# First raw-engine version of the fused embedding gather, two-layer feature-crossing network and dense tower, software-pipelined over 32 tiles

A Trainium2 kernel in raw Bass, reviewed for correctness before it was run.

## The reference

~~~python
import numpy as np
import jax
import jax.numpy as jnp
def _softmax(x, axis=-1):
    return jax.nn.softmax(x, axis=axis)
def _gelu(x):
    return jax.nn.gelu(x, approximate=True)
def _silu(x):
    return jax.nn.silu(x)
def _sigmoid(x):
    return jax.nn.sigmoid(x)
def _layernorm(x, axis=-1, eps=1e-05):
    m = jnp.mean(x, axis=axis, keepdims=True)
    v = jnp.var(x, axis=axis, keepdims=True)
    return (x - m) / jnp.sqrt(v + eps)
def _scatter_add(tgt, idx, src, axis=0):
    return tgt.at[idx].add(src)
def _segment_sum(src, seg, n):
    return jax.ops.segment_sum(src, seg, n)
kernel_name = 'mk_dlrm_tower_d1_rec_r8_e8b203'
def setup_inputs(seed: int=0):
    np.random.seed(seed)
    _w = jnp.asarray
    def _rec_inputs():
        import jax
        import jax.numpy as jnp
        _tk = jax.random.key(seed)
        dense_ctx = jax.random.normal(jax.random.fold_in(_tk, 190), (512, 16), jnp.float32)
        ids = jnp.stack([jax.random.randint(jax.random.fold_in(_tk, 200 + f), (512,), 0, v, jnp.int32) for f, v in enumerate([1250, 125000, 125000, 1000, 125000, 1000, 12500, 1000, 1250, 12500, 1250, 125000, 1250, 1000, 12500, 1000, 1250, 1000, 1250, 1250, 1250, 1000, 12500, 125000, 1000, 12500, 1000, 125000, 1000, 1000, 1250, 12500, 12500, 12500, 1250, 12500, 12500, 1000, 1250, 12500, 1250, 1250, 1250, 1000, 1250, 12500, 12500, 1250])], axis=1)
        tbl_0 = 0.05 * jax.random.normal(jax.random.fold_in(_tk, 500 + 0), (1250, 32), jnp.float32)
        tbl_1 = 0.05 * jax.random.normal(jax.random.fold_in(_tk, 500 + 1), (125000, 32), jnp.float32)
        tbl_2 = 0.05 * jax.random.normal(jax.random.fold_in(_tk, 500 + 2), (125000, 32), jnp.float32)
        tbl_3 = 0.05 * jax.random.normal(jax.random.fold_in(_tk, 500 + 3), (1000, 32), jnp.float32)
        tbl_4 = 0.05 * jax.random.normal(jax.random.fold_in(_tk, 500 + 4), (125000, 32), jnp.float32)
        tbl_5 = 0.05 * jax.random.normal(jax.random.fold_in(_tk, 500 + 5), (1000, 32), jnp.float32)
        tbl_6 = 0.05 * jax.random.normal(jax.random.fold_in(_tk, 500 + 6), (12500, 32), jnp.float32)
        tbl_7 = 0.05 * jax.random.normal(jax.random.fold_in(_tk, 500 + 7), (1000, 32), jnp.float32)
        tbl_8 = 0.05 * jax.random.normal(jax.random.fold_in(_tk, 500 + 8), (1250, 32), jnp.float32)
        tbl_9 = 0.05 * jax.random.normal(jax.random.fold_in(_tk, 500 + 9), (12500, 32), jnp.float32)
        tbl_10 = 0.05 * jax.random.normal(jax.random.fold_in(_tk, 500 + 10), (1250, 32), jnp.float32)
        tbl_11 = 0.05 * jax.random.normal(jax.random.fold_in(_tk, 500 + 11), (125000, 32), jnp.float32)
        tbl_12 = 0.05 * jax.random.normal(jax.random.fold_in(_tk, 500 + 12), (1250, 32), jnp.float32)
        tbl_13 = 0.05 * jax.random.normal(jax.random.fold_in(_tk, 500 + 13), (1000, 32), jnp.float32)
        tbl_14 = 0.05 * jax.random.normal(jax.random.fold_in(_tk, 500 + 14), (12500, 32), jnp.float32)
        tbl_15 = 0.05 * jax.random.normal(jax.random.fold_in(_tk, 500 + 15), (1000, 32), jnp.float32)
        tbl_16 = 0.05 * jax.random.normal(jax.random.fold_in(_tk, 500 + 16), (1250, 32), jnp.float32)
        tbl_17 = 0.05 * jax.random.normal(jax.random.fold_in(_tk, 500 + 17), (1000, 32), jnp.float32)
        tbl_18 = 0.05 * jax.random.normal(jax.random.fold_in(_tk, 500 + 18), (1250, 32), jnp.float32)
        tbl_19 = 0.05 * jax.random.normal(jax.random.fold_in(_tk, 500 + 19), (1250, 32), jnp.float32)
        tbl_20 = 0.05 * jax.random.normal(jax.random.fold_in(_tk, 500 + 20), (1250, 32), jnp.float32)
        tbl_21 = 0.05 * jax.random.normal(jax.random.fold_in(_tk, 500 + 21), (1000, 32), jnp.float32)
        tbl_22 = 0.05 * jax.random.normal(jax.random.fold_in(_tk, 500 + 22), (12500, 32), jnp.float32)
        tbl_23 = 0.05 * jax.random.normal(jax.random.fold_in(_tk, 500 + 23), (125000, 32), jnp.float32)
        tbl_24 = 0.05 * jax.random.normal(jax.random.fold_in(_tk, 500 + 24), (1000, 32), jnp.float32)
        tbl_25 = 0.05 * jax.random.normal(jax.random.fold_in(_tk, 500 + 25), (12500, 32), jnp.float32)
        tbl_26 = 0.05 * jax.random.normal(jax.random.fold_in(_tk, 500 + 26), (1000, 32), jnp.float32)
        tbl_27 = 0.05 * jax.random.normal(jax.random.fold_in(_tk, 500 + 27), (125000, 32), jnp.float32)
        tbl_28 = 0.05 * jax.random.normal(jax.random.fold_in(_tk, 500 + 28), (1000, 32), jnp.float32)
        tbl_29 = 0.05 * jax.random.normal(jax.random.fold_in(_tk, 500 + 29), (1000, 32), jnp.float32)
        tbl_30 = 0.05 * jax.random.normal(jax.random.fold_in(_tk, 500 + 30), (1250, 32), jnp.float32)
        tbl_31 = 0.05 * jax.random.normal(jax.random.fold_in(_tk, 500 + 31), (12500, 32), jnp.float32)
        tbl_32 = 0.05 * jax.random.normal(jax.random.fold_in(_tk, 500 + 32), (12500, 32), jnp.float32)
        tbl_33 = 0.05 * jax.random.normal(jax.random.fold_in(_tk, 500 + 33), (12500, 32), jnp.float32)
        tbl_34 = 0.05 * jax.random.normal(jax.random.fold_in(_tk, 500 + 34), (1250, 32), jnp.float32)
        tbl_35 = 0.05 * jax.random.normal(jax.random.fold_in(_tk, 500 + 35), (12500, 32), jnp.float32)
        tbl_36 = 0.05 * jax.random.normal(jax.random.fold_in(_tk, 500 + 36), (12500, 32), jnp.float32)
        tbl_37 = 0.05 * jax.random.normal(jax.random.fold_in(_tk, 500 + 37), (1000, 32), jnp.float32)
        tbl_38 = 0.05 * jax.random.normal(jax.random.fold_in(_tk, 500 + 38), (1250, 32), jnp.float32)
        tbl_39 = 0.05 * jax.random.normal(jax.random.fold_in(_tk, 500 + 39), (12500, 32), jnp.float32)
        tbl_40 = 0.05 * jax.random.normal(jax.random.fold_in(_tk, 500 + 40), (1250, 32), jnp.float32)
        tbl_41 = 0.05 * jax.random.normal(jax.random.fold_in(_tk, 500 + 41), (1250, 32), jnp.float32)
        tbl_42 = 0.05 * jax.random.normal(jax.random.fold_in(_tk, 500 + 42), (1250, 32), jnp.float32)
        tbl_43 = 0.05 * jax.random.normal(jax.random.fold_in(_tk, 500 + 43), (1000, 32), jnp.float32)
        tbl_44 = 0.05 * jax.random.normal(jax.random.fold_in(_tk, 500 + 44), (1250, 32), jnp.float32)
        tbl_45 = 0.05 * jax.random.normal(jax.random.fold_in(_tk, 500 + 45), (12500, 32), jnp.float32)
        tbl_46 = 0.05 * jax.random.normal(jax.random.fold_in(_tk, 500 + 46), (12500, 32), jnp.float32)
        tbl_47 = 0.05 * jax.random.normal(jax.random.fold_in(_tk, 500 + 47), (1250, 32), jnp.float32)
        _rk = jax.random.fold_in(_tk, 7)
        W_top1 = 0.0693375 * jax.random.normal(jax.random.fold_in(_tk, 801), (208, 512), jnp.float32)
        W_top2 = 0.0441942 * jax.random.normal(jax.random.fold_in(_tk, 802), (512, 256), jnp.float32)
        W_top3 = 0.0625 * jax.random.normal(jax.random.fold_in(_tk, 803), (256, 1), jnp.float32)
        b_top1 = jnp.zeros((512,), jnp.float32)
        b_top2 = jnp.zeros((256,), jnp.float32)
        return (dense_ctx, ids, tbl_0, tbl_1, tbl_2, tbl_3, tbl_4, tbl_5, tbl_6, tbl_7, tbl_8, tbl_9, tbl_10, tbl_11, tbl_12, tbl_13, tbl_14, tbl_15, tbl_16, tbl_17, tbl_18, tbl_19, tbl_20, tbl_21, tbl_22, tbl_23, tbl_24, tbl_25, tbl_26, tbl_27, tbl_28, tbl_29, tbl_30, tbl_31, tbl_32, tbl_33, tbl_34, tbl_35, tbl_36, tbl_37, tbl_38, tbl_39, tbl_40, tbl_41, tbl_42, tbl_43, tbl_44, tbl_45, tbl_46, tbl_47, W_top1, b_top1, W_top2, b_top2, W_top3)
    dense_ctx, ids, tbl_0, tbl_1, tbl_2, tbl_3, tbl_4, tbl_5, tbl_6, tbl_7, tbl_8, tbl_9, tbl_10, tbl_11, tbl_12, tbl_13, tbl_14, tbl_15, tbl_16, tbl_17, tbl_18, tbl_19, tbl_20, tbl_21, tbl_22, tbl_23, tbl_24, tbl_25, tbl_26, tbl_27, tbl_28, tbl_29, tbl_30, tbl_31, tbl_32, tbl_33, tbl_34, tbl_35, tbl_36, tbl_37, tbl_38, tbl_39, tbl_40, tbl_41, tbl_42, tbl_43, tbl_44, tbl_45, tbl_46, tbl_47, W_top1, b_top1, W_top2, b_top2, W_top3 = _rec_inputs()
    def _L0_rec_setup():
        import jax, jax.numpy as jnp
        import numpy as np
        B, F, K, C = (256, 48, 32, 128)
        key = jax.random.key(seed)
        k0, k1, k2 = jax.random.split(key, 3)
        x = jax.random.normal(k0, (B, F, K), dtype=jnp.float32)
        W0 = jax.random.normal(k1, (F * F, C), dtype=jnp.float32) * 0.02
        b0 = jnp.zeros((C,), dtype=jnp.float32)
        W1 = jax.random.normal(k2, (F * (C // 2), C), dtype=jnp.float32) * 0.02
        b1 = jnp.zeros((C,), dtype=jnp.float32)
        return {'x': x, 'W0': W0, 'b0': b0, 'W1': W1, 'b1': b1}
    _L0_rec_all = _L0_rec_setup()
    _L0_rec_in = {k: v for k, v in _L0_rec_all.items() if k in ('W0', 'b0', 'W1', 'b1')}
    del _L0_rec_all
    return {'dense_ctx': dense_ctx, 'ids': ids, 'tbl_0': tbl_0, 'tbl_1': tbl_1, 'tbl_2': tbl_2, 'tbl_3': tbl_3, 'tbl_4': tbl_4, 'tbl_5': tbl_5, 'tbl_6': tbl_6, 'tbl_7': tbl_7, 'tbl_8': tbl_8, 'tbl_9': tbl_9, 'tbl_10': tbl_10, 'tbl_11': tbl_11, 'tbl_12': tbl_12, 'tbl_13': tbl_13, 'tbl_14': tbl_14, 'tbl_15': tbl_15, 'tbl_16': tbl_16, 'tbl_17': tbl_17, 'tbl_18': tbl_18, 'tbl_19': tbl_19, 'tbl_20': tbl_20, 'tbl_21': tbl_21, 'tbl_22': tbl_22, 'tbl_23': tbl_23, 'tbl_24': tbl_24, 'tbl_25': tbl_25, 'tbl_26': tbl_26, 'tbl_27': tbl_27, 'tbl_28': tbl_28, 'tbl_29': tbl_29, 'tbl_30': tbl_30, 'tbl_31': tbl_31, 'tbl_32': tbl_32, 'tbl_33': tbl_33, 'tbl_34': tbl_34, 'tbl_35': tbl_35, 'tbl_36': tbl_36, 'tbl_37': tbl_37, 'tbl_38': tbl_38, 'tbl_39': tbl_39, 'tbl_40': tbl_40, 'tbl_41': tbl_41, 'tbl_42': tbl_42, 'tbl_43': tbl_43, 'tbl_44': tbl_44, 'tbl_45': tbl_45, 'tbl_46': tbl_46, 'tbl_47': tbl_47, 'W_top1': W_top1, 'b_top1': b_top1, 'W_top2': W_top2, 'b_top2': b_top2, 'W_top3': W_top3, 'L0_rec_W0': _L0_rec_in['W0'], 'L0_rec_b0': _L0_rec_in['b0'], 'L0_rec_W1': _L0_rec_in['W1'], 'L0_rec_b1': _L0_rec_in['b1']}
def reference(dense_ctx, ids, tbl_0, tbl_1, tbl_2, tbl_3, tbl_4, tbl_5, tbl_6, tbl_7, tbl_8, tbl_9, tbl_10, tbl_11, tbl_12, tbl_13, tbl_14, tbl_15, tbl_16, tbl_17, tbl_18, tbl_19, tbl_20, tbl_21, tbl_22, tbl_23, tbl_24, tbl_25, tbl_26, tbl_27, tbl_28, tbl_29, tbl_30, tbl_31, tbl_32, tbl_33, tbl_34, tbl_35, tbl_36, tbl_37, tbl_38, tbl_39, tbl_40, tbl_41, tbl_42, tbl_43, tbl_44, tbl_45, tbl_46, tbl_47, W_top1, b_top1, W_top2, b_top2, W_top3, L0_rec_W0, L0_rec_b0, L0_rec_W1, L0_rec_b1):
    import jax
    import jax.numpy as jnp
    def _L0_rec_ref(x, W0, b0, W1, b1):
        import jax, jax.numpy as jnp
        import numpy as np
        B, F, K, C = (256, 48, 32, 128)
        x0 = jnp.transpose(x, (0, 2, 1))
        xk = x0
        results = []
        for i, (W, b) in enumerate(((W0, b0), (W1, b1))):
            fv = xk.shape[2]
            cross = jnp.einsum('bkf,bkg->bkfg', x0, xk).reshape(x.shape[0], K, F * fv)
            z = jax.nn.relu(jnp.einsum('bkc,cd->bkd', cross, W) + b)
            if i != 1:
                xk, direct = jnp.split(z, 2, axis=2)
            else:
                direct = z
            results.append(direct)
        out = jnp.concatenate(results, axis=2).sum(axis=1)
        return out
    e = jnp.stack([tbl_0[ids[:, 0]], tbl_1[ids[:, 1]], tbl_2[ids[:, 2]], tbl_3[ids[:, 3]], tbl_4[ids[:, 4]], tbl_5[ids[:, 5]], tbl_6[ids[:, 6]], tbl_7[ids[:, 7]], tbl_8[ids[:, 8]], tbl_9[ids[:, 9]], tbl_10[ids[:, 10]], tbl_11[ids[:, 11]], tbl_12[ids[:, 12]], tbl_13[ids[:, 13]], tbl_14[ids[:, 14]], tbl_15[ids[:, 15]], tbl_16[ids[:, 16]], tbl_17[ids[:, 17]], tbl_18[ids[:, 18]], tbl_19[ids[:, 19]], tbl_20[ids[:, 20]], tbl_21[ids[:, 21]], tbl_22[ids[:, 22]], tbl_23[ids[:, 23]], tbl_24[ids[:, 24]], tbl_25[ids[:, 25]], tbl_26[ids[:, 26]], tbl_27[ids[:, 27]], tbl_28[ids[:, 28]], tbl_29[ids[:, 29]], tbl_30[ids[:, 30]], tbl_31[ids[:, 31]], tbl_32[ids[:, 32]], tbl_33[ids[:, 33]], tbl_34[ids[:, 34]], tbl_35[ids[:, 35]], tbl_36[ids[:, 36]], tbl_37[ids[:, 37]], tbl_38[ids[:, 38]], tbl_39[ids[:, 39]], tbl_40[ids[:, 40]], tbl_41[ids[:, 41]], tbl_42[ids[:, 42]], tbl_43[ids[:, 43]], tbl_44[ids[:, 44]], tbl_45[ids[:, 45]], tbl_46[ids[:, 46]], tbl_47[ids[:, 47]]], axis=1)
    z = _L0_rec_ref(e, L0_rec_W0, L0_rec_b0, L0_rec_W1, L0_rec_b1)
    z = z.reshape(z.shape[0], -1)
    h = jnp.concatenate([z, dense_ctx], axis=1)
    h = jnp.maximum(h @ W_top1 + b_top1, 0.0)
    h = jnp.maximum(h @ W_top2 + b_top2, 0.0)
    y = h @ W_top3
    return y
_drawn_inputs = setup_inputs
def setup_inputs(seed=0):
    import zlib
    import numpy as np
    out = dict(_drawn_inputs(seed))
    spreads = {'b_top1': (0.0, 2.0),
     'b_top2': (0.0, 0.749),
     'L0_rec_b0': (0.0, 0.1),
     'L0_rec_b1': (0.0, 0.319)}
    factors = {'tbl_0': 8.0,
     'tbl_1': 8.0,
     'tbl_2': 8.0,
     'tbl_3': 8.0,
     'tbl_4': 8.0,
     'tbl_5': 8.0,
     'tbl_6': 8.0,
     'tbl_7': 8.0,
     'tbl_8': 8.0,
     'tbl_9': 8.0,
     'tbl_10': 8.0,
     'tbl_11': 8.0,
     'tbl_12': 8.0,
     'tbl_13': 8.0,
     'tbl_14': 8.0,
     'tbl_15': 8.0,
     'tbl_16': 8.0,
     'tbl_17': 8.0,
     'tbl_18': 8.0,
     'tbl_19': 8.0,
     'tbl_20': 8.0,
     'tbl_21': 8.0,
     'tbl_22': 8.0,
     'tbl_23': 8.0,
     'tbl_24': 8.0,
     'tbl_25': 8.0,
     'tbl_26': 8.0,
     'tbl_27': 8.0,
     'tbl_28': 8.0,
     'tbl_29': 8.0,
     'tbl_30': 8.0,
     'tbl_31': 8.0,
     'tbl_32': 8.0,
     'tbl_33': 8.0,
     'tbl_34': 8.0,
     'tbl_35': 8.0,
     'tbl_36': 8.0,
     'tbl_37': 8.0,
     'tbl_38': 8.0,
     'tbl_39': 8.0,
     'tbl_40': 8.0,
     'tbl_41': 8.0,
     'tbl_42': 8.0,
     'tbl_43': 8.0,
     'tbl_44': 8.0,
     'tbl_45': 8.0,
     'tbl_46': 8.0,
     'tbl_47': 8.0,
     'L0_rec_W0': 7.539,
     'L0_rec_W1': 4.924,
     'dense_ctx': 4.539}
    for name, (base, spread) in spreads.items():
        noise = np.random.default_rng([zlib.crc32(name.encode()), seed]).standard_normal(out[name].shape)
        drawn = base * np.exp(spread * noise) if base else spread * noise
        out[name] = jnp.asarray(drawn.astype(out[name].dtype))
    for name, factor in factors.items():
        out[name] = (out[name] * factor).astype(out[name].dtype)
    return out
~~~

## The kernel

A first version; none has passed the check yet.

The kernel gathers 48 embedding tables and forms the pairwise feature products in 16x8 blocks, using 0/1 selection matmuls for the replicated left and right factors. It contracts the products with the cross weights in split float32r (high and low parts) or native fp32. Layer 0 folds the symmetric weights together, so only 6 of its 9 block pairs are computed. Layer 1 of tile s-1 runs in the same step as layer 0 of tile s, with the five engines kept in order by hand-placed semaphores, and a three-layer dense tower follows.

~~~python
import numpy as np
from contextlib import ExitStack
import concourse.bass as bass
from concourse import mybir
F32 = mybir.dt.float32
F32R = mybir.dt.float32r
I32 = mybir.dt.int32
ALU = mybir.AluOpType
ACT = mybir.ActivationFunctionType
AX = mybir.AxisListType
B, F, K, C = 512, 48, 32, 128
HID = C // 2
DENSE = 16
N1, N2 = 512, 256
P = 128
NBLK = B // P
KT = 4
COLS = KT * P
TILES = B * K // COLS
U, V = 8, 16
NA = F // U
NBX, NBY = F // V, HID // V
PAIRS = [(0, b, i) for b in range(NBX) for i in range(b + 1)] + \
        [(1, b, i) for b in range(NBY) for i in range(NA // 2)]
NP = len(PAIRS)
NP0 = sum(1 for p in PAIRS if p[0] == 0)
NP1 = NP - NP0
GROUP = [b if l == 0 else NBX + b for l, b, i in PAIRS]
NG = NBX + NBY
FIRST = [GROUP.index(g) for g in range(NG)]
LAST = [NP - 1 - GROUP[::-1].index(g) for g in range(NG)]
KIND = "PDPNPDPDPNPDPDPNPD"
assert len(KIND) == NP
SPLIT = [j for j in range(NP) if KIND[j] != "N"]
NATIVE = [j for j in range(NP) if KIND[j] == "N"]
RING = NP0
assert NP0 % RING == 0 and NP1 % RING == 0
LEAD = 5
GATHERS_PER_STEP = 7
def pair_index(s, j):
    if isinstance(s, int):
        if s == 0:
            return j
        if s == TILES:
            return NP * s - NP1 + j - NP0
    return s * NP + (j - NP1)
def count(kinds, s, j):
    n0 = sum(1 for x in range(NP0) if KIND[x] in kinds)
    n1 = sum(1 for x in range(NP0, NP) if KIND[x] in kinds)
    here = sum(1 for x in range(j + 1) if KIND[x] in kinds)
    if isinstance(s, int):
        if s == 0:
            return here
        if s == TILES:
            here -= n0
    return s * (n0 + n1) + (here - n1)
def group_index(s, g):
    if isinstance(s, int):
        if s == 0:
            return g
        if s == TILES:
            return NG * s - NBY + g - NBX
    return s * NG + (g - NBY)
def group_bank(s, par, g):
    if isinstance(s, int):
        return group_index(s, g) % 2
    return (par * NG + g - NBY) % 2
def present(s, j):
    if isinstance(s, int):
        return 0 <= s <= TILES and not (s == 0 and j >= NP0) and not (s == TILES and j < NP0)
    return True
def steps(engine, step):
    for s in (-1, 0, 1, 2):
        step(s, s // 2, s % 2)
    with engine.Fori(0, (TILES - 4) // 2) as i:
        step(i * 2 + 3, i + 1, 1)
        step(i * 2 + 4, i + 2, 0)
    for s in (TILES - 1, TILES):
        step(s, s // 2, s % 2)
def has(s, lo, hi):
    return not isinstance(s, int) or lo <= s <= hi
def build(nc, ids, dense, tables, w0, b0, w1, b1, wt1, bt1, wt2, bt2, wt3, out):
    with ExitStack() as ctx:
        def sb(name, shape, dt):
            return ctx.enter_context(nc.sbuf_tensor(name, shape, dt))
        def pb(name, shape, dt):
            return ctx.enter_context(nc.psum_tensor(name, shape, dt))
        def sem(name):
            return ctx.enter_context(nc.semaphore(name))
        idx = sb("idx", [P, NBLK, F], I32)
        rows = sb("rows", [P, F, NBLK * K], F32)
        rows_t = sb("rows_t", [P, KT, P], F32)
        ident = sb("ident", [P, P], F32)
        pick = sb("pick", [P, NA + NBY, P], F32R)
        xs = sb("xs", [P, COLS], F32R)
        left = sb("left", [P, 2, NA, COLS], F32)
        y = sb("y", [P, 2, COLS], F32)
        ys = sb("ys", [P, 2, COLS], F32R)
        z = sb("z", [P, 2, COLS], F32)
        prod = sb("prod", [P, RING, 2, COLS], F32)
        prod_hi = sb("prod_hi", [P, RING, 2, COLS], F32R)
        prod_lo = sb("prod_lo", [P, RING, 2, COLS], F32R)
        w_full = sb("w_full", [P, max(1, len(NATIVE)), 2, C], F32)
        w_hi = sb("w_hi", [P, len(SPLIT), 2, C], F32R)
        w_lo = sb("w_lo", [P, len(SPLIT), 2, C], F32R)
        sums0 = sb("sums0", [P, TILES // 2, P], F32)
        sums1 = sb("sums1", [P, TILES // 2, P], F32)
        bias0 = sb("bias0", [P, 1], F32)
        bias1 = sb("bias1", [P, 1], F32)
        top1 = sb("top1", [P, 2, N1], F32)
        top2 = sb("top2", [P, N1 // P, N2], F32)
        top3 = sb("top3", [P, N2 // P], F32)
        tbias1 = sb("tbias1", [P, N1 // P], F32)
        tbias2 = sb("tbias2", [P, N2 // P], F32)
        dense_in = sb("dense_in", [P, NBLK, DENSE], F32)
        h_in = sb("h_in", [P, 2, B], F32)
        h1 = left[:, 0, 0:N1 // P, :]
        h2 = left[:, 1, 0:N2 // P, :]
        y_out = z[0:1, 0, :]
        pick_f = sums1[:, 0:NA + NBY, :]
        w0_fg = prod[:, 0:3].rearrange("p r e c -> p (r e c)")[:, 0:NA * NBX * C] \
            .rearrange("p (a b c) -> p a b c", a=NA, b=NBX)
        w0_gf = prod[:, 3:6].rearrange("p r e c -> p (r e c)")[:, 0:NA * NBX * C] \
            .rearrange("p (a b c) -> p a b c", a=NA, b=NBX)
        w1_fh = left[:, 0].rearrange("p a c -> p (a c)").rearrange("p (a b c) -> p a b c", a=NA, b=NBY)
        def weight(j):
            layer, b, i = PAIRS[j]
            return (w0_fg, w1_fh)[layer][:, 2 * i:2 * i + 2, b, :]
        acc0 = pb("acc0", [P, COLS], F32)
        acc1 = pb("acc1", [P, COLS], F32)
        right = pb("right", [P, 2, COLS], F32)
        stage = pb("stage", [P, 2, COLS], F32)
        prod_ps = pb("prod_ps", [P, 2, COLS], F32)
        ids_in = sem("ids_in")
        gathered = [sem(f"gathered{m}") for m in range(NBLK)]
        w_in = sem("w_in")
        small_in = sem("small_in")
        dense_inn = sem("dense_inn")
        consts = sem("consts")
        picks = sem("picks")
        pad0 = sem("pad0")
        w_sum = sem("w_sum")
        w_his = sem("w_his")
        w_los = sem("w_los")
        dense_t = sem("dense_t")
        dense_c = sem("dense_c")
        zeroed = sem("zeroed")
        tile_in = sem("tile_in")
        rows_t_ready = sem("rows_t_ready")
        transposed = sem("transposed")
        x_hi = sem("x_hi")
        x_lo = sem("x_lo")
        left_made = sem("left_made")
        left_ready = sem("left_ready")
        right_ready = sem("right_ready")
        multiplied = sem("multiplied")
        hi_ready = sem("hi_ready")
        lo_by_dve = sem("lo_by_dve")
        lo_by_pool = sem("lo_by_pool")
        contracted = sem("contracted")
        y_ready = sem("y_ready")
        y_hi = sem("y_hi")
        y_lo = sem("y_lo")
        z_ready = sem("z_ready")
        summed0 = sem("summed0")
        summed1 = sem("summed1")
        h_ready = sem("h_ready")
        top_mm = sem("top_mm")
        top_act = sem("top_act")
        stored = sem("stored")
        block = ctx.enter_context(nc.Block())
        W_DMAS = U * (2 * NBX + NBY)
        def load_weight(engine, dst, src, u, b):
            engine.dma_start(dst[V * u:V * (u + 1), :, b, :], src[u, b]).then_inc(w_in, 16)
        @block.sync
        def _(sp):
            sp.dma_start(idx[:], ids.rearrange("(m p) f -> p m f", p=P)).then_inc(ids_in, 16)
            for u in range(U):
                for b in range(NBX):
                    load_weight(sp, w0_fg, w0.rearrange("(a u b v) c -> u b v a c", a=NA, u=U, b=NBX), u, b)
                    load_weight(sp, w0_gf, w0.rearrange("(b v a u) c -> u b v a c", b=NBX, v=V, a=NA), u, b)
            sp.dma_start(bias0[:], b0.rearrange("(p o) -> p o", o=1)).then_inc(small_in, 16)
            sp.dma_start(bias1[:], b1.rearrange("(p o) -> p o", o=1)).then_inc(small_in, 16)
            sp.dma_start(tbias1[:], bt1.rearrange("(p n) -> p n", p=P)).then_inc(small_in, 16)
            sp.dma_start(tbias2[:], bt2.rearrange("(p n) -> p n", p=P)).then_inc(small_in, 16)
            sp.dma_start(top3[:], wt3.rearrange("(p n) o -> p (n o)", p=P)).then_inc(small_in, 16)
            sp.dma_start(top2[:], wt2.rearrange("(p n) c -> p n c", p=P)).then_inc(small_in, 16)
            sp.dma_start(top1[:, 1, :], wt1[HID:HID + P, :]).then_inc(small_in, 16)
            sp.dma_start(dense_in[:], dense.rearrange("(m p) d -> p m d", p=P)).then_inc(dense_inn, 16)
            sp.wait_ge(zeroed, 1)
            sp.dma_start(top1[HID:P, 0, :], wt1[0:HID, :]).then_inc(small_in, 16)
            sp.dma_start(top1[0:DENSE, 0, :], wt1[HID + P:HID + P + DENSE, :]).then_inc(small_in, 16)
            sp.wait_ge(top_act, 3)
            sp.dma_start(out.rearrange("b o -> o b"), y_out).then_inc(stored, 16)
            sp.wait_ge(stored, 16)
        @block.gpsimd
        def _(pool):
            def gather(m, f):
                nc.gpsimd.indirect_dma_start(
                    rows[:, f, m * K:(m + 1) * K], None, tables[f],
                    bass.IndirectOffsetOnAxis(ap=idx[:, m, f:f + 1], axis=0)).then_inc(gathered[m], 16)
            pool.wait_ge(ids_in, 16)
            for f in range(F // 2):
                gather(0, f)
            nc.gpsimd.memset(ident[:], 0.0).then_inc(consts, 1)
            nc.gpsimd.memset(pick_f[:], 0.0).then_inc(consts, 1)
            pool.wait_ge(consts, 2)
            nc.gpsimd.affine_select(out=ident[:], in_=ident[:], compare_op=ALU.not_equal, fill=1.0, base=0,
                                    pattern=[[-1, P]], channel_multiplier=1).then_inc(consts, 1)
            lefts = pick_f[:, 0:NA, :].rearrange("p a (u v) -> p a u v", u=U)
            rights = pick_f[:, NA:NA + NBY, :].rearrange("p b (u v) -> p b u v", u=U)
            n = 3
            for base in (0, -HID):
                nc.gpsimd.affine_select(out=lefts, in_=lefts, compare_op=ALU.not_equal, fill=1.0, base=base,
                                        pattern=[[-U, NA], [-1, U], [0, V]], channel_multiplier=1) \
                    .then_inc(consts, 1)
                nc.gpsimd.affine_select(out=rights, in_=rights, compare_op=ALU.not_equal, fill=1.0, base=base,
                                        pattern=[[-V, NBY], [0, U], [-1, V]], channel_multiplier=1) \
                    .then_inc(consts, 1)
                n += 2
                pool.wait_ge(consts, n)
            for f in range(F // 2, F):
                gather(0, f)
            def step(s, gathers=()):
                pairs = [j for j in range(NP) if KIND[j] == "P" and present(s, j)]
                gathers = list(gathers)
                for j in pairs:
                    for m, f in gathers[:1]:
                        gather(m, f)
                    gathers = gathers[1:]
                    pool.wait_ge(hi_ready, count("DP", s, j))
                    nc.gpsimd.tensor_tensor(prod_lo[:, j % RING], prod[:, j % RING],
                                            prod_hi[:, j % RING].bitcast(F32), ALU.subtract) \
                        .then_inc(lo_by_pool, 1)
                for m, f in gathers:
                    gather(m, f)
            def admit():
                pool.sem_inc(tile_in, 1)
            pool.wait_ge(gathered[0], 16 * F)
            for t in range(P // (KT * NBLK)):
                admit()
            tiles_per_block = TILES // NBLK
            queue = [(m, f) for m in range(1, NBLK) for f in range(F)]
            last_gather_step = (NBLK - 1) * tiles_per_block
            for s in range(last_gather_step):
                m = s // tiles_per_block + 1
                mine = [q for q in queue if q[0] == m][:GATHERS_PER_STEP]
                queue = [q for q in queue if q not in mine]
                step(s, mine)
                if s % tiles_per_block == tiles_per_block - 2:
                    pool.wait_ge(gathered[m], 16 * F)
                    for t in range(tiles_per_block):
                        admit()
            assert not queue
            with pool.Fori(last_gather_step, TILES) as s:
                step(s)
            step(TILES)
        @block.tensor
        def _(pe):
            pe.wait_ge(consts, 3)
            pe.wait_ge(dense_inn, 16)
            for m in range(NBLK):
                last = nc.tensor.transpose(acc0[0:DENSE, m * P:(m + 1) * P], dense_in[:, m, :], ident[:])
            last.then_inc(dense_t, 1)
            pe.wait_ge(picks, 1)
            pe.wait_ge(w_his, 1)
            pe.wait_ge(w_los, 1)
            pe.wait_ge(dense_c, 1)
            def transpose(t, par):
                pe.wait_ge(rows_t_ready, t + 1)
                if has(t, 1, TILES):
                    pe.wait_ge(left_ready, t * NA - 1)
                for k in range(KT):
                    last = nc.tensor.transpose(stage[:, par, k * P:(k + 1) * P], rows_t[:, k, :], ident[:])
                last.then_inc(transposed, 1)
            def make_left(t, par, a):
                if a == 0:
                    pe.wait_ge(x_hi, t + 1)
                    pe.wait_ge(x_lo, t + 1)
                if a >= 2 or (a == 0 and has(t, 1, TILES)):
                    pe.wait_ge(left_ready, t * NA + a - (0 if a == 0 else 1))
                nc.tensor.matmul(stage[:, (par + 1 + a) % 2, :], pick[:, a, :], xs[:], start=True, stop=True) \
                    .then_inc(left_made, 1)
            def make_right(s, par, g):
                n = group_index(s, g)
                if not isinstance(n, int) or n >= 2:
                    if g >= 2:
                        done = pair_index(s, LAST[g - 2]) + 1
                        if isinstance(s, int) and s == TILES and g - 2 < NBX:
                            done = pair_index(s - 1, LAST[NG - 2 + (g - NBX)]) + 1
                    else:
                        done = pair_index(s - 1, LAST[g - 2 + NG]) + 1
                    if isinstance(s, int) and s == 1 and g < 2:
                        done = LAST[NBX - 2 + g] + 1
                    pe.wait_ge(multiplied, done)
                if g == NBX:
                    pe.wait_ge(y_hi, s)
                    pe.wait_ge(y_lo, s)
                src = xs[:] if g < NBX else ys[:, (par + 1) % 2, :]
                b = g if g < NBX else g - NBX
                nc.tensor.matmul(right[:, group_bank(s, par, g), :], pick[:, NA + b, :], src,
                                 start=True, stop=True).then_inc(right_ready, 1)
            def contract(s, j):
                layer = PAIRS[j][0]
                acc = (acc0, acc1)[layer][:]
                lo_j, hi_j = (0, NP0 - 1) if layer == 0 else (NP0, NP - 1)
                if j == 0 and has(s, 1, TILES):
                    pe.wait_ge(y_hi, s)
                if j == NP0 and has(s, 2, TILES):
                    pe.wait_ge(z_ready, s - 1)
                slot = j % RING
                if KIND[j] == "N":
                    pe.wait_ge(multiplied, pair_index(s, j) + 1)
                    n = NATIVE.index(j)
                    for e in range(2):
                        last = nc.tensor.matmul(acc, w_full[:, n, e, :], prod[:, slot, e, :],
                                                start=(j == lo_j and e == 0), stop=(j == hi_j and e == 1))
                else:
                    n = SPLIT.index(j)
                    pe.wait_ge(hi_ready, count("DP", s, j))
                    for e in range(2):
                        nc.tensor.matmul(acc, w_hi[:, n, e, :], prod_hi[:, slot, e, :],
                                         start=(j == lo_j and e == 0), stop=False)
                        nc.tensor.matmul(acc, w_lo[:, n, e, :], prod_hi[:, slot, e, :], start=False, stop=False)
                    if KIND[j] == "D":
                        pe.wait_ge(lo_by_dve, count("D", s, j))
                    else:
                        pe.wait_ge(lo_by_pool, count("P", s, j))
                    for e in range(2):
                        last = nc.tensor.matmul(acc, w_hi[:, n, e, :], prod_lo[:, slot, e, :],
                                                start=False, stop=(j == hi_j and e == 1))
                last.then_inc(contracted, 1)
            AT_TRANSPOSE = 7
            AT_LEFT = [11, 11, 13, 13, 15, 15]
            def step(s, half, par):
                for j in range(NP):
                    if has(s, -1, TILES - 2 + 1 - 0) and (not isinstance(s, int) or s + 1 < TILES):
                        if j == AT_TRANSPOSE:
                            transpose(s + 1, 1 - par)
                        for a in range(NA):
                            if AT_LEFT[a] == j:
                                make_left(s + 1, 1 - par, a)
                    for g in range(NG):
                        at = FIRST[g] - LEAD
                        if at < 0 and at + NP == j and (not isinstance(s, int) or -1 <= s < TILES - 1):
                            if g < NBX:
                                make_right(s + 1, 1 - par, g)
                        if at == j and g >= NBX and has(s, 1, TILES):
                            make_right(s, par, g)
                    if present(s, j):
                        contract(s, j)
            steps(pe, step)
            pe.wait_ge(small_in, 16 * 9)
            pe.wait_ge(h_ready, 3)
            banks = [acc0[:], acc1[:], stage[:, 0, :], stage[:, 1, :]]
            for n in range(N1 // P):
                for c in range(2):
                    last = nc.tensor.matmul(banks[n], top1[:, c, :].rearrange("p (m n) -> p n m", m=P)[:, n, :], h_in[:, c, :],
                                            start=(c == 0), stop=(c == 1))
            last.then_inc(top_mm, 1)
            pe.wait_ge(top_act, 1)
            for n in range(N2 // P):
                for c in range(N1 // P):
                    last = nc.tensor.matmul(right[:, n, :], top2[:, c, :].rearrange("p (m n) -> p n m", m=P)[:, n, :], h1[:, c, :],
                                            start=(c == 0), stop=(c == N1 // P - 1))
            last.then_inc(top_mm, 1)
            pe.wait_ge(top_act, 2)
            for c in range(N2 // P):
                last = nc.tensor.matmul(prod_ps[0:1, 0, :], top3[:, c:c + 1], h2[:, c, :],
                                        start=(c == 0), stop=(c == N2 // P - 1))
            last.then_inc(top_mm, 1)
        @block.vector
        def _(dve):
            nc.vector.memset(rows_t[:], 0.0).then_inc(pad0, 1)
            nc.vector.memset(top1[:, 0, :], 0.0)
            nc.vector.memset(h_in[:, 0, :], 0.0).then_inc(zeroed, 1)
            dve.wait_ge(consts, 7)
            nc.vector.tensor_copy(pick[:], pick_f[:]).then_inc(picks, 1)
            dve.wait_ge(zeroed, 1)
            dve.wait_ge(dense_t, 1)
            nc.vector.tensor_copy(h_in[0:DENSE, 0, :], acc0[0:DENSE, :]).then_inc(dense_c, 1)
            dve.wait_ge(w_in, 16 * W_DMAS)
            for b in range(1, NBX):
                last = nc.vector.tensor_tensor(w0_fg[:, 0:2 * b, b, :], w0_fg[:, 0:2 * b, b, :],
                                               w0_gf[:, 0:2 * b, b, :], ALU.add)
            last.then_inc(w_sum, 1)
            dve.wait_ge(w_his, 1)
            for n, j in enumerate(SPLIT):
                last = nc.vector.tensor_tensor(w_lo[:, n], weight(j), w_hi[:, n].bitcast(F32), ALU.subtract)
            last.then_inc(w_los, 1)
            def low_x(t, par):
                dve.wait_ge(x_hi, t + 1)
                nc.vector.tensor_tensor(xs[HID:P, :], stage[0:HID, par, :], xs[0:HID, :].bitcast(F32),
                                        ALU.subtract).then_inc(x_lo, 1)
            def low_y(s, par):
                dve.wait_ge(y_hi, s + 1)
                nc.vector.tensor_tensor(ys[HID:P, par, :], y[0:HID, par, :], ys[0:HID, par, :].bitcast(F32),
                                        ALU.subtract).then_inc(y_lo, 1)
            def multiply(s, par, j):
                layer, b, i = PAIRS[j]
                g = GROUP[j]
                q = pair_index(s, j)
                if j == FIRST[g]:
                    dve.wait_ge(right_ready, group_index(s, g) + 1)
                if layer == 0 and i == b:
                    dve.wait_ge(left_ready, s * NA + 2 * i + 2)
                if not isinstance(q, int) or q >= RING:
                    dve.wait_ge(contracted, q - RING + 1)
                t_par = par if layer == 0 else 1 - par
                dst = prod[:, j % RING]
                if KIND[j] == "D":
                    dst = prod_ps[:]
                    n = count("D", s, j)
                    if not isinstance(n, int) or n >= 2:
                        dve.wait_ge(lo_by_dve, n - 1)
                nc.vector.tensor_tensor(dst, right[:, group_bank(s, par, g), :].unsqueeze(1)
                                        .broadcast_to([P, 2, COLS]), left[:, t_par, 2 * i:2 * i + 2, :],
                                        ALU.mult).then_inc(multiplied, 1)
            def low(s, j):
                dve.wait_ge(hi_ready, count("DP", s, j))
                nc.vector.tensor_tensor(prod_lo[:, j % RING], prod_ps[:],
                                        prod_hi[:, j % RING].bitcast(F32), ALU.subtract).then_inc(lo_by_dve, 1)
            def sum_over_k(src, dst):
                return nc.vector.tensor_reduce(dst, src.rearrange("p t (k b) -> p b (t k)", k=KT), AX.X, ALU.add)
            def sum0(s, half):
                dve.wait_ge(y_ready, s)
                sum_over_k(y[HID:P], sums0[HID:P, bass.ds(half - 1, 1), :].rearrange("p o b -> p (o b)")) \
                    .then_inc(summed0, 1)
            def sum1(s, half):
                dve.wait_ge(z_ready, s - 1)
                sum_over_k(z[:], sums1[:, bass.ds(half - 1, 1), :].rearrange("p o b -> p (o b)")) \
                    .then_inc(summed1, 1)
            def step(s, half, par):
                late = None
                if par == 0 and has(s, 2, TILES):
                    sum0(s, half)
                for j in range(NP):
                    if present(s, j):
                        if late is not None and KIND[j] == "D":
                            low(s, late)
                            late = None
                        multiply(s, par, j)
                        if late is not None:
                            low(s, late)
                            late = None
                        if KIND[j] == "D":
                            late = j
                    elif late is not None:
                        low(s, late)
                        late = None
                    if j == 7 and par == 1 and has(s, 3, TILES):
                        sum1(s, half)
                    if j == 12 and has(s, 0, TILES - 1):
                        low_y(s, par)
                    if j == 13 and has(s, -1, TILES - 2):
                        low_x(s + 1, 1 - par)
                if late is not None:
                    low(s, late)
            steps(dve, step)
            sum1(TILES + 1, TILES // 2)
            dve.wait_ge(summed0, TILES // 2)
            dve.wait_ge(summed1, TILES // 2)
            dve.wait_ge(dense_c, 1)
            per = TILES // 2 // NBLK
            nc.vector.tensor_reduce(h_in[HID:P, 0, :].rearrange("p (m b) -> p m b", m=NBLK),
                                    sums0[HID:P].rearrange("p (m t) b -> p m b t", t=per),
                                    AX.X, ALU.add).then_inc(h_ready, 1)
            nc.vector.tensor_reduce(h_in[:, 1, :].rearrange("p (m b) -> p m b", m=NBLK),
                                    sums1[:].rearrange("p (m t) b -> p m b t", t=per),
                                    AX.X, ALU.add).then_inc(h_ready, 2)
        @block.scalar
        def _(act):
            for u in range(U):
                for b in range(NBY):
                    load_weight(act, w1_fh, w1.rearrange("(a u b v) c -> u b v a c", a=NA, u=U, b=NBY), u, b)
            act.wait_ge(w_sum, 1)
            for j in range(NP):
                if j in NATIVE:
                    last = nc.scalar.copy(w_full[:, NATIVE.index(j)], weight(j))
                else:
                    last = nc.scalar.copy(w_hi[:, SPLIT.index(j)], weight(j))
            last.then_inc(w_his, 1)
            act.wait_ge(pad0, 1)
            act.wait_ge(small_in, 16 * 9)
            act.wait_ge(w_los, 1)
            def take_rows(t):
                act.wait_ge(tile_in, t + 1)
                if has(t, 1, TILES):
                    act.wait_ge(transposed, t)
                nc.scalar.copy(rows_t[:, :, 0:F],
                               rows[:, :, bass.ds(t * KT, KT)].rearrange("p f k -> p k f")) \
                    .then_inc(rows_t_ready, 1)
            def high_x(t, par):
                act.wait_ge(transposed, t + 1)
                if has(t, 1, TILES):
                    act.wait_ge(right_ready, group_index(t - 1, NBX - 1) + 1)
                nc.scalar.copy(xs[0:HID, :], stage[0:HID, par, :]).then_inc(x_hi, 1)
            def store_left(t, par, a):
                act.wait_ge(left_made, t * NA + a + 1)
                if a % 2 == 0 and has(t, 2, TILES):
                    act.wait_ge(multiplied, pair_index(t - 1, NP - NA // 2 + a // 2) + 1)
                nc.scalar.copy(left[:, par, a, :], stage[:, (par + 1 + a) % 2, :]).then_inc(left_ready, 1)
            def high(s, j):
                act.wait_ge(multiplied, pair_index(s, j) + 1)
                src = prod_ps[:] if KIND[j] == "D" else prod[:, j % RING]
                nc.scalar.copy(prod_hi[:, j % RING], src).then_inc(hi_ready, 1)
            def relu0(s, half, par):
                act.wait_ge(contracted, pair_index(s, NP0 - 1) + 1)
                if has(s, 2, TILES):
                    act.wait_ge(summed0, half)
                    act.wait_ge(right_ready, group_index(s - 1, NG - 1) + 1)
                    act.wait_ge(y_lo, s - 1)
                nc.scalar.activation(y[:, par, :], acc0[:], ACT.Relu, bias=bias0[:]).then_inc(y_ready, 1)
                nc.scalar.activation(ys[0:HID, par, :], acc0[0:HID, :], ACT.Relu, bias=bias0[0:HID]) \
                    .then_inc(y_hi, 1)
            def relu1(s, half, par):
                act.wait_ge(contracted, pair_index(s - 1, NP - 1) + 1)
                if has(s, 4, TILES + 1):
                    act.wait_ge(summed1, half - 1)
                nc.scalar.activation(z[:, par, :], acc1[:], ACT.Relu, bias=bias1[:]).then_inc(z_ready, 1)
            def step(s, half, par):
                for j in range(NP):
                    if KIND[j] != "N" and present(s, j):
                        high(s, j)
                    if j == 5 and has(s, 2, TILES):
                        relu1(s, half, par)
                    if j == 8 and has(s, -1, TILES - 2):
                        take_rows(s + 1)
                    if j == 11 and has(s, 0, TILES - 1):
                        relu0(s, half, par)
                    if j == 13 and has(s, -1, TILES - 2):
                        high_x(s + 1, 1 - par)
                    if j >= 15 and has(s, -1, TILES - 2):
                        for a in (2 * (j - 15), 2 * (j - 15) + 1):
                            store_left(s + 1, 1 - par, a)
            steps(act, step)
            relu1(TILES + 1, (TILES + 1) // 2, (TILES + 1) % 2)
            banks = [acc0[:], acc1[:], stage[:, 0, :], stage[:, 1, :]]
            act.wait_ge(top_mm, 1)
            for n in range(N1 // P):
                last = nc.scalar.activation(h1[:, n, :], banks[n], ACT.Relu, bias=tbias1[:, n:n + 1])
            last.then_inc(top_act, 1)
            act.wait_ge(top_mm, 2)
            for n in range(N2 // P):
                last = nc.scalar.activation(h2[:, n, :], right[:, n, :], ACT.Relu, bias=tbias2[:, n:n + 1])
            last.then_inc(top_act, 1)
            act.wait_ge(top_mm, 3)
            nc.scalar.copy(y_out, prod_ps[0:1, 0, :]).then_inc(top_act, 1)
def kernel(**inputs):
    import concourse.bacc as bacc
    from concourse.bass_utils import run_bass_kernel_spmd
    nc = bacc.Bacc("TRN2", target_bir_lowering=False, num_devices=1)
    arrays = {}
    def put(name):
        a = np.ascontiguousarray(inputs[name])
        arrays["in_" + name] = a
        return nc.dram_tensor("in_" + name, a.shape, mybir.dt.from_np(a.dtype), kind="ExternalInput").ap()
    out = nc.dram_tensor("out_y", (B, 1), F32, kind="ExternalOutput").ap()
    tables = [put(f"tbl_{f}") for f in range(F)]
    build(nc, put("ids"), put("dense_ctx"), tables, put("L0_rec_W0"), put("L0_rec_b0"), put("L0_rec_W1"),
          put("L0_rec_b1"), put("W_top1"), put("b_top1"), put("W_top2"), put("b_top2"), put("W_top3"), out)
    r = run_bass_kernel_spmd(nc, [arrays], core_ids=[0])
    return r.results[0]["out_y"]
~~~

## The check

The check is the build for the chip, then a run in the instruction-level simulator with its race detector on. The run must end, and the outputs must be finite and agree with the reference within bounds. The ways it can end:

A. it passes
B. a data race: two accesses to the same memory (SBUF, PSUM or DRAM) that nothing orders, a PSUM bank conflict among them
C. a semaphore race: a wait that different increments can meet, or an increment or clear that is not ordered with a wait and can change what the wait sees
D. deadlock or hang: instructions wait on each other for ever, whether the build finds the cycle, the simulator stops, or the run times out
E. NaN or inf turns up in an output or on the way
F. wrong values: finite, but they differ from the reference by more than the check allows
G. a read of memory that was never written or still holds another tile's data, or an access out of bounds
H. the build refuses the kernel: no space, an operand or instruction that the hardware rules do not allow, or a check of the builder such as low-precision accumulation
I. the chip stops the program with an error

## The review, before the run

**Index arithmetic.** NP=18, NP0=6, NP1=12, NG=7, TILES=32. `pair_index` gives 0..5 at s=0, 6 at (1,0), 563 at (31,17) and 564 at (32,6), so it has no gap. Indices are congruent to j mod 6, so `j % RING` is the true slot. `count` and `group_index` join in the same way at s=1 and s=32. The loop covers s=3..30 with the right `half` and `par`.

**prod, prod_hi, prod_lo.** `dve.wait_ge(contracted, q - RING + 1)` frees a slot after pair q-6. PE had waited on `hi_ready` and `lo_by_*` for that pair, so the ACT, Pool and DVE readers are finished too. Each slot keeps one KIND throughout.

**prod_ps.** A D multiply waits `lo_by_dve >= n-1`, and `low` waits `hi_ready`. Every `low` is issued before the next D multiply, including the `elif late` path at s=0.

**right banks.** Group n waits for the last multiply of group n-2. The special cases hold: s=1 uses LAST[1] and LAST[2]; s=32 uses (31,14) and (31,17). Bank parity agrees between PE and DVE.

**stage banks.** `transpose(t)` reuses the bank of a=4 of tile t-1, and `left_ready >= 6t-1` covers it. a=0 waits `6t`. a=1 overwrites the transposed x, but a=0 has already waited `x_hi` and `x_lo`. a>=2 waits for store a-2.

**acc0, acc1.** `wait_ge(y_hi, s)` and `wait_ge(z_ready, s - 1)` precede the `start=True` matmul. All eight PSUM banks are distinct, so no two accumulation groups share one. The bank-collision rule on the Trainium skill's PSUM page is met by these handoffs.

**xs, ys, y, z, left.** `high_x` waits for group 2 of tile t-1, the last xs reader. `relu0` waits `summed0 >= half`, all layer-1 rights of step s-1, and `y_lo`. `relu1` waits `summed1 >= half-1`, which is 0 at s=3 and 1 at s=4. `store_left` waits pairs 15, 16 and 17, the last readers of each left pair.

**Aliases.** The weights inside `prod` and `left`, and `pick_f` inside `sums1`, are dead before reuse through `w_his`, `w_los` and `picks`. The tower's h1, h2 and y_out sit behind `h_ready` and `top_mm`.

**Deadlock.** The tightest point is PE at j=16 waiting on multiply(s+1,0) before it contracts (s,16). That multiply needs right group 0 (issued at j=13), lefts 0 and 1 (PE j=11, ACT j=15) and contraction through (s,12). All are already issued. PE j=13 waits on store 0, hence multiply 15, which needs contraction only through 9. PE j=7 waits on `take_rows` at ACT j=8, hence multiply 8, which needs contraction through 2. Pool admits block m after step 8m-2, one step early; 7x7=49 gathers cover 48.

**DMA counts.** 80 weight loads and nine small loads match their waits, and each `gathered[m]` is waited only at its full 768. This respects the Trainium skill's DMA page: only the full increment means the data has landed.

**Layout.** The `(p n)` order is used alike for tower weights and biases. h_in rows 64:128, the second plane, and rows 0:16 match the direct0, direct1 and dense rows of W_top1. The gap is zeroed in both operands, and rows_t padding is zeroed before use.

**Space.** SBUF is about 208,400 bytes per partition plus small biases, against about 212,992 usable by the Trainium skill's SBUF page.

**Numerics.** The low part is computed from the stored high part, so any float32r rounding is recovered; only low-by-low is dropped.

**Least trust.** The builder-facing forms: `then_inc(h_ready, 2)` on a compute instruction, the GpSimd `tensor_tensor` into F32R, and the multi-bank DVE write to `prod_ps[:]`. After those come interleaved strided accesses to `rows`, disjoint in bytes but not in bounding range. `zeroed` also covers the top1 memset only through in-order DVE completion.

A 0.57, B 0.11, C 0.04, D 0.06, E 0.02, F 0.06, G 0.03, H 0.10, I 0.01

Forecast: A

## The result

The version passed the check.

## Why

The check reported a pass. No earlier try and no run with a part left out is shown. What follows is read from the code, and every slip named is not run.

**Counting.** With NP=18, NP0=6, NG=7 and TILES=32, `pair_index` runs 0..5 at step 0, starts step 1 at 6 and joins 563 at (31,17) to 564 at (32,6). `group_index` joins 219 at (31,6) to 220 at (32,3). A one-off in a `TILES` branch could make a wait release early, late or never.

**Product ring.** `dve.wait_ge(contracted, q - RING + 1)` requires pair q-6 to be contracted. PE finished that contraction only after `hi_ready` and `lo_by_dve` or `lo_by_pool`, or after `multiplied` for the native slot. So ACT, Pool, DVE and PE are all finished with the slot. KIND repeats along each slot: slots 0, 2 and 4 are P, 1 and 5 are D, 3 is N. Pool therefore reads only SBUF, while the D products in `prod_ps` are finished by DVE.

**PSUM.** The tensors take 1+1+2+2+2 = 8 banks. `stage` carries both transposes and left factors. Left a=4 of tile t-1 uses the bank that `transpose(t)` overwrites, and `pe.wait_ge(left_ready, t * NA - 1)` covers that store. It is not the only guard: by j=7 of step t-1 PE has contracted pair 5 of that step, whose multiply waited for all six lefts of tile t-1. `right` alternates two banks, and PE and DVE both take them from `group_bank`.

**Progress.** PE reaches j=11 and calls `make_left` a=0, which waits for `x_hi` and `x_lo`. Those come from ACT and DVE at j=13, behind multiply(s,13). That multiply needs contraction through (s,7), and PE has issued through (s,10). At j=13 the wait on store 0 leads to multiply(s,15), which needs contraction through (s,9); PE has issued through (s,12). At j=16, `make_right` for group 2 of tile s+1 waits on multiply(s+1,0). DVE must first finish `low(s, 17)`, whose `hi_ready` comes from ACT at j=17. Both need at most contraction through (s,12), and PE has issued through (s,15). Each of these places has three pairs to spare. At j=14, `make_right` for group 1 of tile s+1 waits on multiply(s,17), which needs contraction through (s,11); PE has issued through (s,13), so two pairs are to spare there.

Had `AT_LEFT[0]` been 7, PE's wait would stand before its own `contract(s, 7)`. Multiply(s,13) stands ahead of `low_x` in DVE order and needs that contraction, so the engines would wait in a circle.

**Gathers.** Block m's 48 gathers fit the seven steps up to 8m-2 (7x7=49). Pool then waits `gathered[m]` at 768, and `take_rows` first uses the block at step 8m-1. With six per step, 42 would be issued by then and that wait would hang.

**Values.** `w0_fg` plus `w0_gf` is formed only for `0:2 * b`, the blocks below the diagonal. The diagonal block already holds both orders, so adding there would count those terms twice. The low parts are differences from the stored high parts.

**Space.** The SBUF tensors sum to about 208,400 bytes per partition, and the build accepted them.

The evidence does not settle how large the numerical margin is, since only a pass is reported. Nor does a pass show which other waits are redundant.

## On a chip

A simulator pass leaves run time and on-chip DMA behaviour open: the hang-debugging skill page lists too many descriptors for the Pool queue's carveout as a cause of hangs, and this code issues 24 indirect gathers in a row twice at the start. The actual rounding of float32r on silicon also stays open, since nothing shown states it.

## The review in hindsight

The forecast was right. What decided it was working through the index arithmetic at steps 0, 1, 31 and 32 and then tracing each reuse to its last reader and the PE waits at j=7, j=13 and j=16 back to contractions already issued. The forms it trusted least, the builder-facing ones such as `then_inc(h_ready, 2)` and the GpSimd subtract into F32R, were accepted.

The deadlock section has a real gap. It calls j=16 "The tightest point" and lists the needs of multiply(s+1,0) as "right group 0 (issued at j=13), lefts 0 and 1 (PE j=11, ACT j=15) and contraction through (s,12)". DVE must also finish `low(s, 17)` first, which passes through ACT at j=17.

It never traces the j=11 wait on `x_hi` and `x_lo`, whose producers sit at j=13 on ACT and DVE. Both chains close, with three pairs of slack at j=11 and at j=16. The j=14 wait on multiply(s,17), which that section also leaves out, has two, so j=16 is not the tightest.

## What to carry to other kernels

In a software-pipelined kernel with one counter per event, check that the index formulas have no gap or overlap at the first and last steps, then check each slot and bank against its last reader. For every wait placed ahead of an engine's own later work, follow the producer through its whole in-order queue, and count how many units of that later work it needs. For DMA into a buffer, wait on the full completion count, as the Trainium skill's DMA page requires.
